# A change to a kernel

A Trainium2 kernel in Tile for eight cores. Each change is traced through the code before it is run; then its result is given, and at the end why.

## The inputs

From the reference program:

~~~python
kernel_name = 'mk_seq_postln_d1_jaxref_r8_88e634'
~~~

The reference program's inputs, by name, type and shape, before any split over the cores:

~~~text
L0_attn_hidden_states: bfloat16 [4, 512, 256]
L0_attn_Wq: bfloat16 [256, 256]
L0_attn_Wk: bfloat16 [256, 256]
L0_attn_Wv: bfloat16 [256, 256]
L0_attn_Wb: bfloat16 [256, 8]
L0_attn_conv_q: bfloat16 [256, 4]
L0_attn_conv_k: bfloat16 [256, 4]
L0_attn_conv_v: bfloat16 [256, 4]
L0_attn_norm_w: bfloat16 [32]
L0_attn_Wo: bfloat16 [256, 256]
L0_ffn_Wr: bfloat16 [256, 8]
L0_ffn_Wg: bfloat16 [8, 256, 176]
L0_ffn_Wu: bfloat16 [8, 256, 176]
L0_ffn_Wd: bfloat16 [8, 176, 256]
~~~

## The kernel

This version passes the check below.

~~~python
import ml_dtypes
import numpy as np
from concourse import mybir
from concourse.libnrt import ArmIdentity, get_dma_mask_from_physical
BF = mybir.dt.bfloat16
F32 = mybir.dt.float32
U16 = mybir.dt.uint16
I32 = mybir.dt.int32
ALU = mybir.AluOpType
AX = mybir.AxisListType
ACT = mybir.ActivationFunctionType
POOL = mybir.EngineType.Pool
SP = mybir.EngineType.SP
P = 128
NE, NI = 8, 176
LN_EXP_TABLE, SILU_TABLE = 6, 18
LEVELS = (1, 2, 4, 8, 16)
def input_shard_spec():
    return {"L0_attn_hidden_states": (("core_a", "core_b"), "hbm", None)}
class Peer:
    def __init__(self, arm, rank, table):
        src = arm.pa
        dst = table[src.node_id, arm.logical - arm.logical % 8 + rank]
        assert dst.rid == src.rid
        self.to = dict(
            pid=dst.pnc,
            routing_id=dst.rid,
            dma_engine_mask=get_dma_mask_from_physical(src.phys, dst.phys),
        )
        self.n_in = bin(get_dma_mask_from_physical(dst.phys, src.phys)).count("1")
def core_table():
    arms = [ArmIdentity(k, n=512) for k in range(512)]
    return {(a.pa.node_id, a.logical): a.pa for a in arms}
def constants():
    i = np.arange(32)[:, None]
    j = np.arange(32)[None, :]
    def level(s):
        return (i // (2 * s) == j // (2 * s)) & (i // s % 2 == 1) & (j // s % 2 == 0)
    four = lambda m: np.tile(m.astype(np.float32), (4, 1))
    cols = {"i32": four(i == j), "ident": np.eye(P), "bd": np.kron(np.eye(4), np.ones((32, 32))) / 32.0}
    cols["ones"] = np.ones((P, 1))
    cols["m1"] = four(level(1))
    for s in LEVELS[1:]:
        cols[f"m{s}"] = four(level(s).T | (i == j))
    cols["below"] = four(i > j)
    cols["causal_t"] = four(i <= j)
    sel = np.zeros((P, NE * NI))
    for e in range(NE):
        sel[e, e * NI : (e + 1) * NI] = -0.5
    cols["esel"] = sel
    at, off = {}, 0
    for k, v in cols.items():
        at[k] = (off, v.shape[1])
        off += v.shape[1]
    return np.concatenate(list(cols.values()), axis=1).astype(ml_dtypes.bfloat16), at
def kernel(tc, ins, outs):
    nc = tc.nc
    table = core_table()
    ins = {k.removeprefix("L0_"): v for k, v in ins.items()}
    x, out = ins["attn_hidden_states"], outs[0]
    pe, dve, act, pool, sp = nc.tensor, nc.vector, nc.scalar, nc.gpsimd, nc.sync
    with (
        tc.sbuf_pool(name="sb", bufs=1) as sb,
        tc.psum_pool(name="ps", bufs=1) as ps_pool,
        tc.manual_schedule(),
    ):
        count = [0]
        def T(name, shape, dtype=BF):
            return sb.tile(list(shape), dtype, name=name)
        def PS(shape, tag, dtype=F32):
            count[0] += 1
            bufs = {"m": 6, "c": 1, "o": 1}[tag]
            return ps_pool.tile(list(shape), dtype, name=f"ps_{tag}_{count[0]}", tag=tag, bufs=bufs)
        def act_table(index):
            act.add_instruction(
                mybir.InstLoadActFuncSet(
                    name=nc.get_next_instruction_name(), ins=[], outs=[], act_func_set_id=index
                )
            )
        cnp, at = constants()
        cdram = nc.inline_tensor(cnp, name="consts")
        cst = T("cst", list(cnp.shape))
        ncst = at["esel"][0]
        def C(name):
            o, n = at[name]
            return cst[:, o : o + n]
        W = {n: T("w" + n, [P, 2, 256]) for n in "kvq"}
        CW = {n: T("cw" + n, [P, 2, 4]) for n in "kvq"}
        xt = T("xt", [P, 2, 256])
        wb = T("wb", [P, 2, 8])
        wo = T("wo", [P, 2, 256])
        nw = T("nw", [P, 1])
        wr = T("wr", [P, 2, 8])
        wg = T("wg", [P, 2, NE * NI])
        wu = T("wu", [P, 2, NE * NI])
        wd = T("wd", [P, 11, 256])
        def load_w(eng, n):
            eng.dma_start(out=W[n][:], in_=ins["attn_W" + n].rearrange("(t p) c -> p t c", p=P))
        def load_cw(eng, n):
            eng.dma_start(out=CW[n][:], in_=ins["attn_conv_" + n].rearrange("(g p) i -> p g i", p=P))
        sp.dma_start(out=xt[:], in_=x[0].rearrange("(t p) d -> p t d", p=P))
        act.dma_start(out=cst[:, :ncst], in_=cdram[:, :ncst])
        load_cw(sp, "k")
        load_w(sp, "k")
        load_w(act, "v")
        load_cw(sp, "q")
        load_w(sp, "q")
        load_cw(sp, "v")
        sp.dma_start(out=wb[:], in_=ins["attn_Wb"].rearrange("(t p) h -> p t h", p=P))
        sp.dma_start(out=wo[:], in_=ins["attn_Wo"].rearrange("(t p) c -> p t c", p=P))
        for q in range(4):
            sp.dma_start(out=nw[32 * q : 32 * q + 32, :], in_=ins["attn_norm_w"].rearrange("(p o) -> p o", o=1))
        sp.dma_start(out=wr[:], in_=ins["ffn_Wr"].rearrange("(t p) h -> p t h", p=P))
        sp.dma_start(out=cst[:, ncst:], in_=cdram[:, ncst:])
        for dst, src in ((wg, "ffn_Wg"), (wu, "ffn_Wu")):
            for t in range(2):
                sp.dma_start(
                    out=dst[:, t, :].rearrange("p (e i) -> p e i", e=NE),
                    in_=ins[src][:, P * t : P * t + P, :].rearrange("e p i -> p e i"),
                )
        sp.dma_start(out=wd[:], in_=ins["ffn_Wd"].rearrange("e i h -> (e i) h").rearrange("(j p) h -> p j h", p=P))
        halo_in = T("halo_in", [P, 6])
        s_in = T("s_in", [P, 64])
        every = T("every", [P, 2, 8, 256])
        warm = T("warm", [P, 512])
        eps = T("eps", [P, 2], F32)
        st = T("st", [P, 2, 5, 2, 64])
        sbd = T("sbd", [P, 16, 2, P])
        cpad = T("cpad", [P, 2, P])
        dve.memset(warm[:], 0.0)
        pool.memset(halo_in[:], 0.0)
        pool.memset(s_in[:], 0.0)
        dve.memset(sbd[:], 0.0)
        act_table(SILU_TABLE)
        quad = lambda t, q: t[32 * q : 32 * q + 32]
        w_ps = PS([P, 512], "o")
        for k in range(88):
            q = k % 4
            pe.matmul(quad(w_ps, q)[:, :P], quad(warm, q)[:, :32], quad(warm, q)[:, :P], start=True, stop=True)
        def spin(n, cols=512):
            w = PS([P, cols], "m")
            for _ in range(n):
                pe.matmul(w[:], warm[:, 0:P], warm[:, :cols], start=True, stop=True)
        def spin_tiles(w, cols):
            for q in range(4):
                pe.matmul(quad(w, q), quad(warm, q)[:, :32], quad(warm, q)[:, :cols], start=True, stop=True)
        ident = C("ident")
        ov = out.rearrange("b (h t p) d -> p t (b h) d", p=P, t=2)
        CG = lambda m, n=16: C(m).unsqueeze(1).to_broadcast([P, n, 32])
        flat = lambda t: t[:].rearrange("p a b -> p (a b)")
        with tc.collective(
            replica_groups=[list(range(8))], shared_outs=[halo_in[:], s_in[:], every[:]], sems=4
        ) as cc:
            diag = T("diag", [P, 3, 2, 4, P])
            def make_diag(eng, jn, g):
                eng.tensor_tensor(
                    out=diag[:, jn, g],
                    in0=ident.unsqueeze(1).to_broadcast([P, 4, P]),
                    in1=CW["kvq"[jn]][:, g, :].unsqueeze(2).to_broadcast([P, 4, P]),
                    op=ALU.mult,
                )
            make_diag(dve, 0, 0)
            make_diag(dve, 0, 1)
            xT = T("xT", [P, 2, 256])
            halo_out = T("halo_out", [P, 6])
            xT_ps = [PS([P, 256], "m", BF) for _ in range(2)]
            for kt in range(2):
                for t in range(2):
                    pe.transpose(xT_ps[kt][:, P * t : P * t + P], xt[:, t, P * kt : P * kt + P], ident)
                act.copy(xT[:, kt, :], xT_ps[kt][:])
            spin(1)
            pool.tensor_copy(halo_out[:].rearrange("p (a b) -> p a b", a=2), xT[:, :, 253:256])
            sem_halo, sem_s, sem_y0, sem_y1 = cc.sems
            def pair_send(dst, src, sem):
                for arm in tc.SwitchCoreId([POOL]):
                    rank = arm.logical % 8
                    peer = Peer(arm, rank ^ 1, table)
                    if rank % 2 == 0:
                        cc.remote_dma(dst[:], src[:], remote_sem=sem, **peer.to)
                    else:
                        cc.wait_inc(sem, peer.n_in, acquire=[dst[:]])
            pair_send(halo_in, halo_out, sem_halo)
            pr = T("pr", [P, 6, 260])
            halo_ps = PS([P, 6, 3], "c")
            wb_rep = T("wb_rep", [P, 2, 8, 32])
            nd = T("nd", [P, 16, 64])
            M1 = T("M1", [P, 16, 32])
            def project(jn):
                pss = [PS([P, 256], "m") for _ in range(2)]
                for g in range(2):
                    for kt in range(2):
                        pe.matmul(
                            pss[g][:], W["kvq"[jn]][:, kt, P * g : P * g + P], xT[:, kt, :], start=kt == 0, stop=kt == 1
                        )
                act.copy(pr[:, 2 * jn, 3:259], pss[0][:])
                (act.copy if jn == 1 else dve.tensor_copy)(pr[:, 2 * jn + 1, 3:259], pss[1][:])
            by_hg = lambda t: t.rearrange("p (c h) i -> p h c i", h=2)
            tok = lambda t: t.rearrange("p h (c i) -> p h c i", i=32)
            def convolve(jn, dst, first=lambda: None):
                ps = PS([P, 2, 256], "m")
                for i in (3, 2, 1, 0):
                    for g in range(2):
                        pe.matmul(
                            ps[:, g, :], diag[:, jn, g, i, :], pr[:, 2 * jn + g, i : i + 256],
                            start=i == 3 and g == 0, stop=i == 0, skip_group_check=True,
                        )
                    if i == 3:
                        first()
                act.activation(by_hg(dst), tok(ps[:]), ACT.Silu)
            kq = T("kq", [P, 16, 64])
            vT = T("vT", [P, 16, 32])
            kT, qT = kq[:, :, 0:32], kq[:, :, 32:64]
            project(0)
            project(2)
            make_diag(pool, 2, 1)
            pool.memset(eps[:, 0:1], 32 * 1e-5 * 1e-6)
            pool.memset(eps[:, 1:2], 1e-5)
            pool.memset(cpad[:], 0.0)
            def halo():
                for jn in range(3):
                    for g in range(2):
                        for kt in range(2):
                            pe.matmul(
                                halo_ps[:, 2 * jn + g, :],
                                W["kvq"[jn]][:, kt, P * g : P * g + P],
                                halo_in[:, 3 * kt : 3 * kt + 3],
                                start=kt == 0,
                                stop=kt == 1,
                            )
                dve.tensor_copy(pr[:, :, 0:3], halo_ps[:])
            act.copy(wb_rep[:], wb[:].unsqueeze(3).to_broadcast([P, 2, 8, 32]))
            convolve(0, kT, halo)
            make_diag(dve, 2, 0)
            ksq = T("ksq", [P, 16, 32])
            dve.tensor_tensor(out=ksq[:], in0=kT, in1=kT, op=ALU.mult)
            beta_ps = PS([P, 2, 256], "m")
            for g in range(2):
                for kt in range(2):
                    pe.matmul(
                        beta_ps[:, g, :],
                        wb_rep[:, kt, 4 * g : 4 * g + 4, :].rearrange("p h r -> p (h r)"),
                        xT[:, kt, :],
                        start=kt == 0,
                        stop=kt == 1,
                    )
            bs = T("bs", [P, 2, 256])
            act.activation(bs[:], beta_ps[:], ACT.Tanh, scale=0.5)
            bt = T("bt", [P, 16, 32])
            dve.transpose(by_hg(bt[:]), tok(bs[:]))
            make_diag(pool, 1, 0)
            make_diag(pool, 1, 1)
            convolve(2, qT)
            HALF = [[(g, q) for g in range(8 * h, 8 * h + 8) for q in range(4)] for h in range(2)]
            over = lambda t, h: t[:, 8 * h : 8 * h + 8].unsqueeze(2).to_broadcast([P, 8, 32])
            hs_ = [slice(0, 8), slice(8, 16)]
            pool.tensor_copy(M1[:], CG("i32"))
            pool.tensor_copy(nd[:].rearrange("p g (a j) -> p (g a) j", a=2), CG("i32", 32))
            n_ps = PS([P, 16], "c")
            for g, q in HALF[0] + HALF[1]:
                pe.matmul(
                    quad(n_ps, q)[:, g : g + 1], quad(ksq, q)[:, g, :], quad(C("ones"), q), start=True, stop=True
                )
            project(1)
            a_ps = []
            for h in range(2):
                a = PS([P, 8, 64], "m")
                for g, q in HALF[h]:
                    pe.matmul(
                        quad(a, q)[:, g - 8 * h, :], quad(kq, q)[:, g, 0:32], quad(kq, q)[:, g, :], start=True, stop=True
                    )
                a_ps.append(a)
            ne = T("ne", [P, 16], F32)
            kr = T("kr", [P, 16], F32)
            nbeta = T("nbeta", [P, 16], F32)
            bp = T("bp", [P, 16], F32)
            yb = T("yb", [P, 16], I32)
            y0 = T("y0", [P, 16], F32)
            pk = T("pk", [P, 16, 64])
            pkb = T("pkb", [P, 16, 64])
            na = T("na", [P, 16, 32])
            vp = T("vp", [P, 16, 32])
            ptr = T("ptr", [P, 16, 32])
            E = T("E", [P, 16, 32])
            dve.tensor_scalar(out=ne[:], in0=n_ps[:], scalar1=1e-6, scalar2=None, op0=ALU.add)
            dve.tensor_scalar(out=nbeta[:], in0=bt[:, :, 0], scalar1=1.0, scalar2=-0.5, op0=ALU.add, op1=ALU.mult)
            dve.reciprocal(kr[:], ne[:])
            dve.tensor_scalar(out=yb[:], in0=ne[:].bitcast(I32), scalar1=1, scalar2=None, op0=ALU.logical_shift_right)
            dve.tensor_tensor(out=bp[:], in0=nbeta[:], in1=kr[:], op=ALU.mult)
            dve.tensor_scalar(
                out=y0[:].bitcast(I32), in0=yb[:], scalar1=-1, scalar2=0x5F3759DF, op0=ALU.mult, op1=ALU.add
            )
            for h in range(2):
                dve.tensor_tensor(out=na[:, hs_[h]], in0=a_ps[h][:, :, 0:32], in1=over(bp, h), op=ALU.mult)
            for h in range(2):
                dve.copy_predicated(M1[:, hs_[h]], CG("m1", 8).bitcast(U16), na[:, hs_[h]])
            for h in range(2):
                dve.transpose(E[:, hs_[h]], M1[:, hs_[h]])
                dve.copy_predicated(nd[:, hs_[h], 0:32], CG("below", 8).bitcast(U16), na[:, hs_[h]])
                act.copy(ptr[:, hs_[h]], a_ps[h][:, :, 32:64])
            dve.transpose(pk[:, :, 0:32], kT)
            for h in range(2):
                pool.tensor_tensor(out=pkb[:, hs_[h], 32:64], in0=pk[:, hs_[h], 0:32], in1=over(bp, h), op=ALU.mult)
            convolve(1, vT[:])
            for k in range(3):
                t1, t2, t3, y1 = (T(f"nt{k}{m}", [P, 16], F32) for m in "abcd")
                pool.tensor_tensor(out=t1[:], in0=y0[:], in1=y0[:], op=ALU.mult)
                pool.tensor_tensor(out=t2[:], in0=t1[:], in1=ne[:], op=ALU.mult)
                pool.tensor_scalar(out=t3[:], in0=t2[:], scalar1=-0.5, scalar2=1.5, op0=ALU.mult, op1=ALU.add)
                pool.tensor_tensor(out=y1[:], in0=t3[:], in1=y0[:], op=ALU.mult)
                y0 = y1
            sk = T("sk", [P, 16], F32)
            pool.tensor_tensor(out=sk[:], in0=y0[:], in1=ne[:], op=ALU.mult)
            pool.tensor_tensor(out=sk[:], in0=sk[:], in1=bp[:], op=ALU.mult)
            dve.transpose(vp[:], vT[:])
            for h in range(2):
                pool.tensor_tensor(out=pkb[:, hs_[h], 0:32], in0=vp[:, hs_[h]], in1=over(sk, h), op=ALU.mult)
            qsq = T("qsq", [P, 16, 32])
            bdq = T("bdq", [P, P])
            wos = T("wos", [P, 2, 256])
            nwf = T("nwf", [P, 1], F32)
            identf = T("identf", [P, P], F32)
            wrf = T("wrf", [P, 2, 8], F32)
            l_ps = [PS([P, 8, 64], "m") for _ in range(2)]
            xt_ps = [PS([P, 8, 32], "m") for _ in range(2)]
            sem = lambda n: [tc.alloc_semaphore(f"{n}{h}") for h in range(2)]
            made, kept, turned = sem("made"), sem("kept"), sem("turned")
            done = {}
            for h in range(2):
                done[(made[h], 6)] = [nd, E, l_ps[h], xt_ps[h]]
                done[(kept[h], 5)] = [nd, l_ps[h]]
                done[(turned[h], 5)] = [E, xt_ps[h]]
            with tc.tile_critical(name="levels", done=done):
                with pe.Fori(0, 6) as i:
                    for h in range(2):
                        pe.wait_ge(turned[h], i)
                        pe.wait_ge(kept[h], i)
                        for g, q in HALF[h]:
                            pe.matmul(
                                quad(xt_ps[h], q)[:, g - 8 * h, :], quad(nd, q)[:, g, 0:32], quad(E, q)[:, g, :],
                                start=True, stop=True,
                            )
                        for g, q in HALF[h]:
                            mm = pe.matmul(
                                quad(l_ps[h], q)[:, g - 8 * h, :], quad(E, q)[:, g, :], quad(nd, q)[:, g, :],
                                start=True, stop=True,
                            )
                        mm.then_inc(made[h], 1)
                for k in range(5):
                    for h in range(2):
                        s_ = hs_[h]
                        dve.wait_ge(made[h], k + 1)
                        act.wait_ge(made[h], k + 1)
                        if k < 4:
                            e = dve.tensor_tensor(out=E[:, s_], in0=xt_ps[h][:], in1=CG(f"m{2 << k}", 8), op=ALU.mult)
                        else:
                            e = dve.tensor_copy(E[:, s_], xt_ps[h][:])
                        if k < 3:
                            n = act.copy(nd[:, s_, :], l_ps[h][:])
                        elif k == 3:
                            n = act.copy(nd[:, s_, 0:32], l_ps[h][:, :, 32:64])
                        else:
                            n = act.copy(nd[:, s_, :], pkb[:, s_, :])
                        e.then_inc(turned[h], 1)
                        n.then_inc(kept[h], 1)
            for h in range(2):
                pool.tensor_tensor(out=pk[:, hs_[h], 32:64], in0=ptr[:, hs_[h]], in1=CG("causal_t", 8), op=ALU.mult)
            ws = T("ws", [P, 16, 64])
            mt = T("mt", [P, 16, 32])
            qt = T("qt", [P, 16, 32])
            m_ps = [PS([P, 8, 64], "m") for _ in range(2)]
            for h in range(2):
                for lo in (32, 0):
                    (act.copy if h else dve.tensor_copy)(ws[:, hs_[h], lo : lo + 32], l_ps[h][:, :, lo : lo + 32])
            for h in range(2):
                for g, q in HALF[h]:
                    pe.matmul(
                        quad(m_ps[h], q)[:, g - 8 * h, :], quad(ws, q)[:, g, 32:64], quad(pk, q)[:, g, :],
                        start=True, stop=True,
                    )
                act.copy(mt[:, hs_[h]], m_ps[h][:, :, 0:32])
            for seg in range(2):
                pool.memset(st[:, seg, 0, :, 0:32], 0.0)
                pool.tensor_copy(st[:, seg, 0, :, 32:64], CG("i32", 2))
            pool.tensor_tensor(out=qsq[:], in0=qT, in1=qT, op=ALU.mult)
            pool.tensor_scalar(out=bdq[:], in0=C("bd"), scalar1=32 * 32 * 1e-5, scalar2=None, op0=ALU.mult)
            pool.tensor_scalar(out=nwf[:], in0=nw[:], scalar1=-1.0, scalar2=None, op0=ALU.mult)
            pool.tensor_copy(identf[:], ident)
            pool.tensor_scalar(out=wrf[:], in0=wr[:], scalar1=0.5, scalar2=None, op0=ALU.mult)
            s_ps = [PS([P, 2, 64], "c"), PS([P, 2, 64], "m")]
            o_ps = PS([P, 16, 32], "o")
            spare = PS([P, 256], "m")
            for seg in range(2):
                for q in range(4):
                    pe.matmul(
                        quad(s_ps[seg], q)[:], quad(C("i32"), q), quad(st, q)[:, seg, 0],
                        start=True, stop=False, skip_group_check=True,
                    )
            def own_part(c):
                for hg in range(2):
                    g = 2 * c + hg
                    for q in range(4):
                        pe.matmul(
                            quad(o_ps, q)[:, g, :], quad(ws, q)[:, g, 0:32], quad(pk, q)[:, g, 32:64],
                            start=g == 0, stop=False, skip_group_check=True,
                        )
            def spread(h, qs):
                for q in qs:
                    dve.tensor_copy(
                        quad(sbd, q)[:, hs_[h], :, 32 * q : 32 * q + 32],
                        quad(st, q)[:, h, 0:4].rearrange("p c h (s v) -> p (c h) s v", s=2),
                    )
            for k in range(4):
                for seg in range(2):
                    for hg in range(2):
                        g = 8 * seg + 2 * k + hg
                        for q in range(4):
                            pe.matmul(
                                quad(s_ps[seg], q)[:, hg, :], quad(mt, q)[:, g, :], quad(st, q)[:, seg, k, hg, :],
                                start=False, stop=False, skip_group_check=True,
                            )
                        for q in range(4):
                            pe.matmul(
                                quad(s_ps[seg], q)[:, hg, 0:32], quad(pk, q)[:, g, 0:32], quad(ws, q)[:, g, 0:32],
                                start=False, stop=False, skip_group_check=True,
                            )
                dve.tensor_copy(st[:, 0, k + 1], s_ps[0][:])
                act.copy(st[:, 1, k + 1], s_ps[1][:])
                own_part(k)
                own_part(4 + k)
                spin_tiles(spare, 256)
                if k < 2:
                    dve.tensor_tensor(out=qt[:, hs_[k]], in0=m_ps[k][:, :, 32:64], in1=qT[:, hs_[k]], op=ALU.add)
                if k == 2:
                    spread(0, (0, 1))
            phiT = T("phiT", [P, 2, 2, 32])
            s_out = T("s_out", [P, 64])
            s_mid = T("s_mid", [P, 64])
            def compose(seg, state, dst):
                for hg in range(2):
                    for q in range(4):
                        pe.matmul(
                            quad(s_ps[seg], q)[:, hg, 0:32], quad(phiT, q)[:, seg, hg, :], state(q, hg),
                            start=False, stop=True, skip_group_check=True,
                        )
                dve.tensor_copy(dst[:].rearrange("p (h v) -> p h v", h=2), s_ps[seg][:, :, 0:32])
            dve.transpose(phiT[:, 1], st[:, 1, 4, :, 32:64])
            spread(0, (2, 3))
            compose(1, lambda q, hg: quad(st, q)[:, 0, 4, hg, 0:32], s_out)
            pair_send(s_in, s_out, sem_s)
            pool.tensor_scalar(out=wos[:], in0=wo[:], scalar1=nwf[:], scalar2=None, op0=ALU.mult)
            spread(1, range(4))
            dve.transpose(phiT[:, 0], st[:, 0, 4, :, 32:64])
            act_table(LN_EXP_TABLE)
            qh = T("qh", [P, 16, 32])
            qh_ps = [PS([P, 8, 32], "m") for _ in range(2)]
            a_out = [PS([P, 256], "m") for _ in range(2)]
            r_ps = [PS([P, 256], "m") for _ in range(2)]
            f = lambda t, h: t[:, hs_[h]].rearrange("p g i -> p (g i)")
            for h in range(2):
                for g in range(8 * h, 8 * h + 8):
                    pe.matmul(qh_ps[h][:, g - 8 * h, :], sbd[:, g, 1, :], qt[:, g, :], start=True, stop=True)
                    pe.matmul(o_ps[:, g, :], sbd[:, g, 0, :], qt[:, g, :], start=False, stop=False, skip_group_check=True)
                act.copy(qh[:, hs_[h]], qh_ps[h][:])
            for h in range(2):
                pe.matmul(r_ps[h][:], bdq[:], f(qsq, h), start=True, stop=False)
                pe.matmul(a_out[h][:], ident, xt[:, h, :], start=True, stop=False)
            on = T("on", [P, 2, 256])
            osq = T("osq", [P, 16, 32])
            rl = [T(f"rl{h}", [P, 256], F32) for h in range(2)]
            rr = [T(f"rr{h}", [P, 256]) for h in range(2)]
            compose(0, lambda q, hg: quad(s_in, q)[:, 32 * hg : 32 * hg + 32], s_mid)
            for h in range(2):
                r = lambda t, q, hg: quad(t, q)[:, hs_[h], :].rearrange("p (c h) i -> p h c i", h=2)[:, hg]
                for hg in range(2):
                    for q in range(4):
                        pe.matmul(
                            r(o_ps, q, hg), quad((s_in, s_mid)[h], q)[:, 32 * hg : 32 * hg + 32], r(qh, q, hg),
                            start=False, stop=h == 1 and hg == 1, skip_group_check=True,
                        )
                act.activation(osq[:, hs_[h]], o_ps[:, hs_[h]], ACT.Square)
            spin(1)
            for h in range(2):
                pe.matmul(r_ps[h][:], C("bd"), f(osq, h), start=False, stop=True)
            spin(2)
            def normalize(h):
                act.activation(rl[h][:], r_ps[h][:], ACT.Ln, bias=eps[:, 0:1])
                act.activation(rr[h][:], rl[h][:], ACT.Exp, scale=-0.5)
                dve.tensor_tensor(
                    out=tok(on[:])[:, :, 4 * h : 4 * h + 4],
                    in0=o_ps[:, hs_[h]].rearrange("p (c h) i -> p h c i", h=2),
                    in1=rr[h][:].rearrange("p (c h i) -> p h c i", h=2, i=32),
                    op=ALU.mult,
                )
                for hg in range(2):
                    pe.matmul(a_out[h][:], on[:, hg, P * h : P * h + P], wos[:, hg, :], start=False, stop=hg == 1)
            x1 = T("x1", [P, 2, 256], F32)
            x1b = T("x1b", [P, 2, 256])
            x1T = T("x1T", [P, 2, 256])
            x1Tf = T("x1Tf", [P, 2, 256], F32)
            x1T_ps = [PS([P, 2, P], "m") for _ in range(2)]
            class Norm:
                def __init__(self, src, dst, name):
                    self.src, self.dst = src, dst
                    self.stats = T(f"{name}_st", [P, 6], F32)
                    self.mv = T(f"{name}_mv", [P, 2], F32)
                    self.ve = T(f"{name}_ve", [P, 1], F32)
                    self.rs = T(f"{name}_rs", [P, 1], F32)
                def collect(self):
                    dve.bn_stats(self.stats[:], self.src)
                def scale(self):
                    dve.bn_aggr(self.mv[:], self.stats[:])
                    act.activation(self.ve[:], self.mv[:, 1:2], ACT.Ln, bias=eps[:, 1:2])
                    act.activation(self.rs[:], self.ve[:], ACT.Exp, scale=-0.5)
                def apply(self):
                    dve.tensor_scalar(
                        out=self.dst, in0=self.src, scalar1=self.mv[:, 0:1], scalar2=self.rs[:],
                        op0=ALU.subtract, op1=ALU.mult,
                    )
            ln1 = [Norm(a_out[t][:], x1[:, t, :], f"ln1{t}") for t in range(2)]
            normalize(0)
            spin(1)
            ln1[0].collect()
            normalize(1)
            spin(3)
            ln1[0].scale()
            ln1[1].collect()
            ln1[1].scale()
            for t in range(2):
                ln1[t].apply()
                for kt in range(2):
                    pe.transpose(x1T_ps[t][:, kt, :], x1[:, t, P * kt : P * kt + P], identf[:])
                pool.tensor_copy(x1b[:, t, :], x1[:, t, :])
                spin(1)
            act_table(SILU_TABLE)
            for t in range(2):
                act.copy(x1T[:, :, P * t : P * t + P], x1T_ps[t][:])
            for t in range(2):
                dve.tensor_copy(x1Tf[:, :, P * t : P * t + P], x1T_ps[t][:])
            y_ps = PS([P, 2, 256], "o")
            hs = T("hs", [P, 11, 256])
            sg = T("sg", [P, 11, 256])
            cb = T("cb", [P, 11, 256])
            esel = C("esel")
            g_ps, u_ps, c_ps = {}, {}, {}
            span = lambda j0: range(j0, min(j0 + 2, 11))
            def gates(j0):
                g_ps[j0] = PS([P, 2, 256], "m")
                u_ps[j0] = PS([P, 2, 256], "m")
                for ps, w in ((g_ps[j0], wg), (u_ps[j0], wu)):
                    for j in span(j0):
                        for kt in range(2):
                            pe.matmul(
                                ps[:, j - j0, :], w[:, kt, P * j : P * j + P], x1T[:, kt, :], start=kt == 0, stop=kt == 1
                            )
                js = slice(j0, j0 + len(span(j0)))
                act.activation(sg[:, js, :], g_ps[j0][:, : len(span(j0)), :], ACT.Silu)
            def hidden(j0):
                js, n = slice(j0, j0 + len(span(j0))), len(span(j0))
                c_ps = PS([P, 2, 256], "m")
                for j in span(j0):
                    pe.matmul(c_ps[:, j - j0, :], esel[:, P * j : P * j + P], cT[:], start=True, stop=True)
                act.copy(cb[:, js, :], c_ps[:, :n, :])
                dve.tensor_tensor(out=sg[:, js, :], in0=sg[:, js, :], in1=u_ps[j0][:, :n, :], op=ALU.mult)
                dve.tensor_tensor(out=hs[:, js, :], in0=sg[:, js, :], in1=cb[:, js, :], op=ALU.mult)
            def down(j0):
                for j in span(j0):
                    for t in range(2):
                        pe.matmul(
                            y_ps[:, t, :], hs[:, j, P * t : P * t + P], wd[:, j, :],
                            start=False, stop=j == 10, skip_group_check=True,
                        )
            gates(0)
            l_ps = PS([P, 2, 8], "c")
            for t in range(2):
                for kt in range(2):
                    pe.matmul(l_ps[:, t, :], x1Tf[:, kt, P * t : P * t + P], wrf[:, kt, :], start=kt == 0, stop=kt == 1)
            top = T("top", [P, 2, 8], F32)
            mid = T("mid", [P, 2, 1], F32)
            th = T("th", [P, 2, 8], F32)
            sel = T("sel", [P, 2, 8], F32)
            for t in range(2):
                dve.max(top[:, t, :], l_ps[:, t, :])
            dve.tensor_tensor(out=mid[:], in0=top[:, :, 0:1], in1=top[:, :, 1:2], op=ALU.add)
            dve.tensor_tensor(out=sel[:], in0=l_ps[:], in1=top[:, :, 1:2].to_broadcast([P, 2, 8]), op=ALU.is_ge)
            for t in range(2):
                act.activation(th[:, t, :], l_ps[:, t, :], ACT.Tanh, bias=mid[:, t, :], scale=-2.0)
            dve.scalar_tensor_tensor(
                out=cpad[:, :, 0:8], in0=th[:], scalar=1.0, in1=sel[:], op0=ALU.subtract, op1=ALU.mult
            )
            gates(2)
            for t in range(2):
                pe.matmul(y_ps[:, t, :], ident, x1b[:, t, :], start=t == 0, stop=False, skip_group_check=True)
            cT_ps = PS([P, 256], "c", BF)
            for t in range(2):
                pe.transpose(cT_ps[:, P * t : P * t + P], cpad[:, t, :], ident)
            cT = T("cT", [P, 256])
            dve.tensor_copy(cT[:], cT_ps[:])
            hidden(0)
            for j0 in range(4, 12, 2):
                gates(j0)
                hidden(j0 - 2)
                down(j0 - 4)
            hidden(10)
            down(8)
            act_table(LN_EXP_TABLE)
            down(10)
            ln2 = [Norm(y_ps[:, t, :], every[:, t, 0, :], f"ln2{t}") for t in range(2)]
            ln2[0].collect()
            ln2[0].scale()
            ln2[1].collect()
            ln2[1].scale()
            ln2[0].apply()
            ln2[1].apply()
            for arm in tc.SwitchCoreId([POOL, SP]):
                rank = arm.logical % 8
                if rank:
                    peer = Peer(arm, 0, table)
                    for t, sem in ((0, sem_y0), (1, sem_y1)):
                        cc.remote_dma(every[:, t, rank, :], every[:, t, 0, :], remote_sem=sem, **peer.to)
                else:
                    n = sum(Peer(arm, m, table).n_in for m in range(1, 8))
                    for t, sem in ((0, sem_y0), (1, sem_y1)):
                        cc.wait_inc(sem, n, acquire=[every[:, t, 1:8, :]])
                        sp.dma_start(out=ov[:, t], in_=every[:, t])
~~~

## The check

Each version is built for the chip and then run in the instruction-level simulator with its race detector on. The run must end, and the outputs must be finite and agree with the reference within bounds. A version can fail by a data race, a semaphore race, a deadlock, NaN or inf, wrong values, a read of memory that it has not written, or a refusal by the build. The simulator fills memory that was never written with NaN and refuses most reads of bytes that still belong to an earlier tile. Tile gives a tile its slot at its first write; tiles of one tag take their slots in the order in which the code first writes them, while other ready work may be reordered; a deadlock over slots is found when the kernel is built.

## Change 1, to the kernel above

~~~diff
--- before.py
+++ after.py
@@ -297,40 +297,36 @@
                 dve.transpose(E[:, hs_[h]], M1[:, hs_[h]])
                 dve.copy_predicated(nd[:, hs_[h], 0:32], CG("below", 8).bitcast(U16), na[:, hs_[h]])
                 act.copy(ptr[:, hs_[h]], a_ps[h][:, :, 32:64])
-            dve.transpose(pk[:, :, 0:32], kT)
-            for h in range(2):
-                pool.tensor_tensor(out=pkb[:, hs_[h], 32:64], in0=pk[:, hs_[h], 0:32], in1=over(bp, h), op=ALU.mult)
             convolve(1, vT[:])
-            for k in range(3):
-                t1, t2, t3, y1 = (T(f"nt{k}{m}", [P, 16], F32) for m in "abcd")
+            for k in range(2):
+                t1, t2, y1 = (T(f"nt{k}{m}", [P, 16], F32) for m in "abc")
                 pool.tensor_tensor(out=t1[:], in0=y0[:], in1=y0[:], op=ALU.mult)
-                pool.tensor_tensor(out=t2[:], in0=t1[:], in1=ne[:], op=ALU.mult)
-                pool.tensor_scalar(out=t3[:], in0=t2[:], scalar1=-0.5, scalar2=1.5, op0=ALU.mult, op1=ALU.add)
-                pool.tensor_tensor(out=y1[:], in0=t3[:], in1=y0[:], op=ALU.mult)
+                pool.scalar_tensor_tensor(out=t2[:], in0=t1[:], scalar=-0.5, in1=ne[:], op0=ALU.mult, op1=ALU.mult)
+                pool.scalar_tensor_tensor(out=y1[:], in0=t2[:], scalar=1.5, in1=y0[:], op0=ALU.add, op1=ALU.mult)
                 y0 = y1
             sk = T("sk", [P, 16], F32)
-            pool.tensor_tensor(out=sk[:], in0=y0[:], in1=ne[:], op=ALU.mult)
-            pool.tensor_tensor(out=sk[:], in0=sk[:], in1=bp[:], op=ALU.mult)
-            dve.transpose(vp[:], vT[:])
-            for h in range(2):
-                pool.tensor_tensor(out=pkb[:, hs_[h], 0:32], in0=vp[:, hs_[h]], in1=over(sk, h), op=ALU.mult)
+            pool.tensor_tensor(out=sk[:], in0=y0[:], in1=nbeta[:], op=ALU.mult)
             qsq = T("qsq", [P, 16, 32])
             bdq = T("bdq", [P, P])
             wos = T("wos", [P, 2, 256])
             nwf = T("nwf", [P, 1], F32)
             identf = T("identf", [P, P], F32)
             wrf = T("wrf", [P, 2, 8], F32)
+            wsv = T("wsv", [P, 16, 32])
+            mt = T("mt", [P, 16, 32])
+            qt = T("qt", [P, 16, 32])
             l_ps = [PS([P, 8, 64], "m") for _ in range(2)]
             xt_ps = [PS([P, 8, 32], "m") for _ in range(2)]
             sem = lambda n: [tc.alloc_semaphore(f"{n}{h}") for h in range(2)]
             made, kept, turned = sem("made"), sem("kept"), sem("turned")
-            done = {}
-            for h in range(2):
-                done[(made[h], 6)] = [nd, E, l_ps[h], xt_ps[h]]
-                done[(kept[h], 5)] = [nd, l_ps[h]]
-                done[(turned[h], 5)] = [E, xt_ps[h]]
+            packed, scaled, qk = (tc.alloc_semaphore(n) for n in ("packed", "scaled", "qk"))
+            done = {(packed, 2): [pk, vp], (scaled, 2): [pkb], (qk, 2): [pk]}
+            for h in range(2):
+                done[(made[h], 7)] = [nd, E, l_ps[h], xt_ps[h]]
+                done[(kept[h], 6)] = [nd, l_ps[h], wsv, pkb, pk]
+                done[(turned[h], 6)] = [E, xt_ps[h], wsv]
             with tc.tile_critical(name="levels", done=done):
-                with pe.Fori(0, 6) as i:
+                with pe.Fori(0, 7) as i:
                     for h in range(2):
                         pe.wait_ge(turned[h], i)
                         pe.wait_ge(kept[h], i)
@@ -345,39 +341,58 @@
                                 start=True, stop=True,
                             )
                         mm.then_inc(made[h], 1)
-                for k in range(5):
+                pool.wait_ge(packed, 1)
+                for h in range(2):
+                    pool.tensor_tensor(
+                        out=pkb[:, hs_[h], 32:64], in0=pk[:, hs_[h], 0:32], in1=over(bp, h), op=ALU.mult
+                    )
+                pool.wait_ge(packed, 2)
+                for h in range(2):
+                    pool.tensor_tensor(
+                        out=pkb[:, hs_[h], 0:32], in0=vp[:, hs_[h]], in1=over(sk, h), op=ALU.mult
+                    ).then_inc(scaled, 1)
+                for h in range(2):
+                    pool.tensor_tensor(
+                        out=pk[:, hs_[h], 32:64], in0=ptr[:, hs_[h]], in1=CG("causal_t", 8), op=ALU.mult
+                    ).then_inc(qk, 1)
+                for k in range(6):
                     for h in range(2):
                         s_ = hs_[h]
+                        n_part, d_part = l_ps[h][:, :, 0:32], l_ps[h][:, :, 32:64]
                         dve.wait_ge(made[h], k + 1)
                         act.wait_ge(made[h], k + 1)
                         if k < 4:
                             e = dve.tensor_tensor(out=E[:, s_], in0=xt_ps[h][:], in1=CG(f"m{2 << k}", 8), op=ALU.mult)
+                        elif k == 4:
+                            e = dve.tensor_copy(E[:, s_], xt_ps[h][:])
                         else:
-                            e = dve.tensor_copy(E[:, s_], xt_ps[h][:])
+                            e = dve.tensor_copy(E[:, s_], d_part)
                         if k < 3:
                             n = act.copy(nd[:, s_, :], l_ps[h][:])
                         elif k == 3:
-                            n = act.copy(nd[:, s_, 0:32], l_ps[h][:, :, 32:64])
+                            n = act.copy(nd[:, s_, 0:32], d_part)
+                        elif k == 4:
+                            act.wait_ge(scaled, h + 1)
+                            n = act.copy(nd[:, s_, :], pkb[:, s_, :])
                         else:
-                            n = act.copy(nd[:, s_, :], pkb[:, s_, :])
-                        e.then_inc(turned[h], 1)
+                            act.wait_ge(qk, h + 1)
+                            n = act.copy(nd[:, s_, :], pk[:, s_, :])
+                            if h == 0:
+                                e = dve.tensor_copy(wsv[:, s_], n_part)
+                            else:
+                                e.then_inc(turned[h], 1)
+                                act.wait_ge(turned[h], 6)
+                                n = act.copy(wsv[:, s_], n_part)
+                                e = None
+                        if e is not None:
+                            e.then_inc(turned[h], 1)
                         n.then_inc(kept[h], 1)
-            for h in range(2):
-                pool.tensor_tensor(out=pk[:, hs_[h], 32:64], in0=ptr[:, hs_[h]], in1=CG("causal_t", 8), op=ALU.mult)
-            ws = T("ws", [P, 16, 64])
-            mt = T("mt", [P, 16, 32])
-            qt = T("qt", [P, 16, 32])
-            m_ps = [PS([P, 8, 64], "m") for _ in range(2)]
-            for h in range(2):
-                for lo in (32, 0):
-                    (act.copy if h else dve.tensor_copy)(ws[:, hs_[h], lo : lo + 32], l_ps[h][:, :, lo : lo + 32])
-            for h in range(2):
-                for g, q in HALF[h]:
-                    pe.matmul(
-                        quad(m_ps[h], q)[:, g - 8 * h, :], quad(ws, q)[:, g, 32:64], quad(pk, q)[:, g, :],
-                        start=True, stop=True,
-                    )
-                act.copy(mt[:, hs_[h]], m_ps[h][:, :, 0:32])
+                    if k == 0:
+                        dve.transpose(pk[:, :, 0:32], kT).then_inc(packed, 1)
+                    elif k == 1:
+                        dve.transpose(vp[:], vT[:]).then_inc(packed, 1)
+            for h in range(2):
+                act.copy(mt[:, hs_[h]], l_ps[h][:, :, 0:32])
             for seg in range(2):
                 pool.memset(st[:, seg, 0, :, 0:32], 0.0)
                 pool.tensor_copy(st[:, seg, 0, :, 32:64], CG("i32", 2))
@@ -388,7 +403,6 @@
             pool.tensor_scalar(out=wrf[:], in0=wr[:], scalar1=0.5, scalar2=None, op0=ALU.mult)
             s_ps = [PS([P, 2, 64], "c"), PS([P, 2, 64], "m")]
             o_ps = PS([P, 16, 32], "o")
-            spare = PS([P, 256], "m")
             for seg in range(2):
                 for q in range(4):
                     pe.matmul(
@@ -400,7 +414,7 @@
                     g = 2 * c + hg
                     for q in range(4):
                         pe.matmul(
-                            quad(o_ps, q)[:, g, :], quad(ws, q)[:, g, 0:32], quad(pk, q)[:, g, 32:64],
+                            quad(o_ps, q)[:, g, :], quad(wsv, q)[:, g, :], quad(pk, q)[:, g, 32:64],
                             start=g == 0, stop=False, skip_group_check=True,
                         )
             def spread(h, qs):
@@ -420,16 +434,15 @@
                             )
                         for q in range(4):
                             pe.matmul(
-                                quad(s_ps[seg], q)[:, hg, 0:32], quad(pk, q)[:, g, 0:32], quad(ws, q)[:, g, 0:32],
+                                quad(s_ps[seg], q)[:, hg, 0:32], quad(pk, q)[:, g, 0:32], quad(wsv, q)[:, g, :],
                                 start=False, stop=False, skip_group_check=True,
                             )
                 dve.tensor_copy(st[:, 0, k + 1], s_ps[0][:])
                 act.copy(st[:, 1, k + 1], s_ps[1][:])
                 own_part(k)
                 own_part(4 + k)
-                spin_tiles(spare, 256)
                 if k < 2:
-                    dve.tensor_tensor(out=qt[:, hs_[k]], in0=m_ps[k][:, :, 32:64], in1=qT[:, hs_[k]], op=ALU.add)
+                    dve.tensor_tensor(out=qt[:, hs_[k]], in0=l_ps[k][:, :, 32:64], in1=qT[:, hs_[k]], op=ALU.add)
                 if k == 2:
                     spread(0, (0, 1))
             phiT = T("phiT", [P, 2, 2, 32])
~~~

### Trace

1. Hunks in order.
 - Hunk 1, before the block: `dve.transpose(pk…)`, both `pkb` products and `dve.transpose(vp…)` leave. Newton goes from three trips to two and uses `pool.scalar_tensor_tensor`. `sk` becomes `y0*nbeta`. `wsv` is new; `mt` and `qt` move up. Semaphores `packed`, `scaled`, `qk` are added, the `done` values change, and `pe.Fori` goes from 6 to 7.
 - Hunk 2, in the block: Pool gains waits and six products, the DVE/ACT loop goes to six trips, and the two transposes arrive. After it, `ws`, `m_ps` and their matmuls are gone, and `mt` is copied from `l_ps`.
 - Hunk 3: `spare` (tag "m") goes.
 - Hunks 4 and 5: `ws[...,0:32]` becomes `wsv`, `spin_tiles` goes, and `qt` reads `l_ps[k]`.

2. Newton algebra. `t2 = (t1 * -0.5) * ne` and `y1 = (t2 + 1.5) * y0` give y(1.5 − 0.5·ne·y²), the old formula. The shift seed has about 3.4% relative error. One trip leaves about 1.5e² = 0.0017, two leave about 4.5e-6. `pkb` is bf16, so the lost third trip is far below its rounding. Old `sk` was y0·ne·bp with `bp = nbeta*kr` and `kr = 1/ne`; ne·kr = 1 leaves y0·nbeta. The values agree.

3. Is `pool.scalar_tensor_tensor` legal? All operands are [P,16] F32 in SBUF and the scalars are immediates, so the Trainium skill's bar on GpSimd touching PSUM is respected. The passing code issues this builder on `dve` only. The Trainium skill does not say whether Pool has the opcode. This remains a modest residual risk of refusal.

4. Semaphore counts. `made[h]`: one increment per Fori trip, 7. `turned[0]`: five in k=0..4, and at k=5 `e` is rebound to the `wsv` copy and incremented, 6. `turned[1]`: five, then `e.then_inc(turned[h], 1)` inside the else, then `e = None` skips the common one, 6. `kept[0]`: 6, the last by the `nd` copy. `kept[1]`: 6, the last by the rebound `n`, the `wsv` copy. `packed` 2, `scaled` 2, `qk` 2. Every `done` key matches its final value.

5. PE trips. i=0 waits for 0 and runs. i=3 waits `turned>=3`, `kept>=3`, met by k=2. i=6 needs 6 and 6, met by k=5. No DVE or ACT trip waits for `made` above 6. Trip 6 of PE leaves `made`=7 with nothing in the block waiting on it.

6. Can Pool close a cycle? Pool waits `packed` 1 then 2; DVE raises them after k=0 and k=1, needing only `made` 1 and 2. ACT at k=4 waits `scaled, h+1`, which needs only Pool. At k=5 `qk, h+1` likewise. ACT's `wait_ge(turned[h], 6)` at h=1 needs DVE's E copy, which waits only `made[1]>=6`. The chain is acyclic.

7. Are `pkb` and `pk` complete when ACT reads them? Pool writes `pkb` 32:64 for both halves with no increment, then 0:32 with `scaled`. The page on GPSIMD in the Trainium skill says a core starts N+1 only after its own share of N, and completion needs all eight cores, so `scaled` at 1 covers the earlier writes too. All these operands stay on the same partitions, so the cross-core staleness warning does not bite. `pk[:, :, 0:32]` is from DVE; ACT does not wait for `packed`, but `qk` comes after Pool's `wait_ge(packed, 2)`, so the order is transitive.

8. Does any PSUM bank see two engines at once? For k<4, DVE reads `xt_ps[h]` and ACT reads `l_ps[h]`, different banks. At k=4 ACT reads only `pkb`. At k=5, h=0 DVE reads both `d_part` and `n_part`, and ACT reads `pk`. At k=5, h=1 DVE reads `d_part` and ACT reads `n_part` of one bank; `act.wait_ge(turned[h], 6)` puts ACT after the E copy. That wait is what keeps the pair apart.

9. Could PE overwrite `l_ps` too early at i=6? For h=0 `turned[0]>=6` is raised by the second DVE copy; the Trainium skill calls the DVE a strict FIFO whose next op starts after the pipe empties, so the unsignalled E copy is done as well. For h=1 `kept[1]>=6` is raised by the `wsv` copy, behind the unsignalled `nd` copy on ACT's FIFO, and E is under `turned[1]`. Both halves of each bank have been read.

10. Semaphore race: each semaphore has one incrementing engine (made PE, turned and packed DVE, kept ACT, scaled and qk Pool). No wait can be met by another engine's count, and nothing clears them.

11. Values of the last trips. i=5: E is the plain copy of `xt_ps`, nd is `pkb`, giving old `l_ps`. `wsv` takes columns 0:32 (old `ws` 0:32), and E takes 32:64 (old `ws` 32:64), both bf16. i=6: `l_ps = E.T @ nd` with nd = `pk`, which is exactly old `m_ps`. The `xt_ps` products in trips 5 and 6 go unread. `mt` from 0:32 and `qt` from 32:64 match the old sources.

12. After the block. `wsv` waits `turned`/`kept` 6; `pk` waits `packed`, `qk`, `kept`; `l_ps` waits `made` 7. `vp` has no later user. `vT`, `kT`, `sk`, `bp`, `ptr` are written before the block and never rewritten. `mt` on ACT and `qt` on DVE read the same `l_ps` bank, and Tile's bank tracking orders them.

13. Slots of "m" (6): l0, l1, xt0, xt1, s_ps[1], qh0. qh1, r0, a0, r1 and a1 reuse the slots of finished tiles: xt0 and xt1 have no reader after the block, the last reads of l0 and l1 are `qt` at k=0 and k=1, issued earlier, and s_ps[1] is finished by `compose(1)`, which precedes them. The following `spin(1)` needs qh0, read by `act.copy(qh…)` beforehand. No slot cycle appears. SBUF shrinks: `ws` 2 KiB out, `wsv` 1 KiB in.

14. Removed blocks: `spin_tiles` wrote only `spare`, which nobody reads. No remaining line names `ws` or `m_ps`. The later rebinding `l_ps = PS([P, 2, 8], "c")` comes after the last `l_ps[k]`.

15. Weighing. The riskiest new access is ACT's read of `n_part` beside DVE's read of `d_part` in one bank, closed by `act.wait_ge(turned[h], 6)`. Counts, algebra and slots agree. What is left is Pool's acceptance of `scalar_tensor_tensor` and the treatment of unsignalled same-engine writes. A pass is expected.

Verdict before the run: it passes the check (chance of passing: 80 in 100).

### Result

The version was refused by the build.

~~~text
ValueError: I-1030: Engine Pool is invalid for TensorScalarPtr instruction. Must be DVE. A scalar_tensor_tensor runs only on the Vector engine (DVE), and the compiler refuses the program. Use nc.vector.scalar_tensor_tensor
~~~

## Trying a fix

Step 3 left this open as a risk, and step 15 repeats it: Pool is refused for scalar_tensor_tensor, the TensorScalarPtr instruction of I-1030. Both t2 and y1 lines in the Newton loop use it. Moving just those two to `dve` keeps the fused formula and two trips.

~~~diff
--- before.py
+++ after.py
@@ -302,6 +302,6 @@
                 t1, t2, y1 = (T(f"nt{k}{m}", [P, 16], F32) for m in "abc")
                 pool.tensor_tensor(out=t1[:], in0=y0[:], in1=y0[:], op=ALU.mult)
-                pool.scalar_tensor_tensor(out=t2[:], in0=t1[:], scalar=-0.5, in1=ne[:], op0=ALU.mult, op1=ALU.mult)
-                pool.scalar_tensor_tensor(out=y1[:], in0=t2[:], scalar=1.5, in1=y0[:], op0=ALU.add, op1=ALU.mult)
+                dve.scalar_tensor_tensor(out=t2[:], in0=t1[:], scalar=-0.5, in1=ne[:], op0=ALU.mult, op1=ALU.mult)
+                dve.scalar_tensor_tensor(out=y1[:], in0=t2[:], scalar=1.5, in1=y0[:], op0=ALU.add, op1=ALU.mult)
                 y0 = y1
             sk = T("sk", [P, 16], F32)
~~~

The kernel already builds `dve.scalar_tensor_tensor` for `cpad`, and no such call remains on Pool. The new DVE-Pool crossings lie before the critical block, where Tile orders them, and add no tile or count. The first refusal may have hidden a fault in the new block, chiefly in how `done` or the race detector treats its unsignalled copies and Pool products. Its counts and waits balance on a recount, so a pass is likely. Chance of passing: 80 in 100.

The patched version passed the check.

The run confirms that the opcode was the fault and that nothing else in change 1 fails this check; the patched version was not run on a chip. The patch cures the fault for the check: two instructions per trip now run on an engine that takes them. It gives up a Newton loop wholly on Pool, since each trip now crosses to DVE and back. Moving the `t1` product to `dve` as well would keep each trip on one engine; that is untested.

## Why change 1 failed

The deciding rule is that a `scalar_tensor_tensor` belongs to the Vector engine alone, and it comes from the build's message. Memory, shape and dtype play no part in it: all tensor operands are [P, 16] F32 tiles in SBUF. Before the change the Pool loop was protected because it spelled the same step with `tensor_tensor` and `tensor_scalar`, and the kernel's one `scalar_tensor_tensor` was already on `dve`.

On a chip. The build refuses this version, so no program exists and nothing reaches a chip.

The trace in hindsight. Step 3 reached the right lines and went wrong in its weighing. It noted that "the passing code issues this builder on `dve` only", then called the matter "a modest residual risk of refusal", and step 15 forecast a pass.

The printed code held a hint: the Pool loop spelled the same Newton step as `tensor_tensor` and `tensor_scalar`, one instruction longer per trip. That suggests the restriction without proving it.

Step 13 omits `spin(2)` after the `osq` matmuls, whose "m" tile comes before `x1T_ps`, and does not follow the later tiles of that tag. It also lists l0, l1, xt0, xt1 in the order of the `tile()` calls, where the block writes `xt_ps[h]` before `l_ps[h]`. The patched version built without a slot deadlock, so the outcome does not turn on it.

Step 9 said that the Vector engine's next op starts after the pipe empties. The Vector engine page of the Trainium skill says that a next op which is not held starts earlier, and that the drain is not a data-visibility fence, so that premise does not show that the unsignalled E copy has landed. The patched version keeps these lines and passes the check. The algebra of step 2 holds, and the patched version keeps it with both fused lines on `dve`.

To carry over. When a change fuses Pool arithmetic into `scalar_tensor_tensor`, check that the opcode exists on that engine; in this build it is accepted on the Vector engine only.
